# A change to a kernel

A Trainium2 kernel in raw Bass. Each change is traced through the code before it is run; then its result is given, and at the end why.

## The inputs

From the reference program:

~~~python
kernel_name = 'mk_gnn_resnorm_d2_gnn_r16_10d177'
~~~

The reference program's inputs, by name, type and shape:

~~~text
x: float32 [6250, 128]
src: int32 [206250]
dst: int32 [206250]
edge_type_4: int32 [206250]
edge_weight: float32 [206250]
L0_gnn_W1: float32 [4, 128, 128]
L0_gnn_b1: float32 [128]
L0_gnn_W2: float32 [4, 128, 128]
L0_gnn_b2: float32 [128]
L0_gnn_W3: float32 [4, 128, 128]
L0_gnn_b3: float32 [128]
L1_gnn_W: float32 [128, 128]
L1_gnn_att_src: float32 [2, 64]
L1_gnn_att_dst: float32 [2, 64]
L1_gnn_bias: float32 [128]
~~~

## The kernel

This version passes the check below. Parts that the changes do not touch are left out, as marked.

~~~python
from contextlib import ExitStack
import concourse.bass as bass
from concourse import mybir
F32, BF16 = mybir.dt.float32, mybir.dt.bfloat16
I32, U32, U16 = mybir.dt.int32, mybir.dt.uint32, mybir.dt.uint16
ALU = mybir.AluOpType
ACT = mybir.ActivationFunctionType
AX = mybir.AxisListType
P = 128
N_NODES, D, N_EDGES, N_TYPES, HEADS = 6250, 128, 206250, 4, 2
HC = D // HEADS
NB = -(-N_NODES // P)
# ... lines 13 to 18 left out
HIST = 26
BW = NB + 1
PARTS = 4
MARK = 1 << 13
GROUPS = [slice(g * 8, min((g + 1) * 8, SPAN)) for g in range(4)]
HALVES = [slice(0, 16), slice(16, SPAN)]
# ... lines 25 to 31 left out
        most = (N_EDGES + NB * (per - 1)) // per
# ... lines 33 to 38 left out
ROW = HEADS * (HC + 1) + HEADS
GAT_W = ROW + HEADS
C = 7
CHUNKS = [slice(c * C, (c + 1) * C) for c in range(NB // C)]
# ... lines 43 to 57 left out
GP = 4
SLOT_SHIFT = (GP * D).bit_length() - 1
# ... lines 60 to 62 left out
ADDS = GRP.steps + 1
DONE_FROM = (3 * CSTEPS + CCOLS) // GP
BATCHES = [range(0, 1)] + [range(n + 1, n + 1 + GP) for n in range(0, NB - 1, GP)]
NBATCH = len(BATCHES)
# ... lines 67 to 73 left out
assert GP * (DONE_FROM + 1) == 3 * CSTEPS + CCOLS + 1 and DONE_FROM + NBATCH < GRP.steps and NB % GP == 1
# ... lines 75 to 81 left out
    def at(self, lag, times=1, plus=0):
        c = (self.base + lag) * times + plus
        return c if self.i is None else self.i * (self.plan.ring * times) + c
# ... lines 85 to 87 left out
def run_steps(eng, plan, behind, ahead, body, last=0):
# ... lines 89 to 97 left out
def wait_apart(eng, sem, value, count):
    eng.wait_ge(sem, value)
    eng.sem_inc(count, 1)
# ... lines 101 to 111 left out
def gnn_kernel(nc, x, src, dst, etype, weight, w1, b1, w2, b2, w3, b3, w_gat, att_src, att_dst,
               bias_gat, out):
    ctx = ExitStack()
    with ctx:
        def sb(name, shape, dt=F32, scope=ctx):
            return scope.enter_context(nc.sbuf_tensor(name, shape, dt))
# ... lines 118 to 123 left out
        gcn_tables = [nc.dram_tensor(f"gcn_table{n}", [NB * P * N_TYPES, D], F32).ap() for n in range(2)]
        gat_table = nc.dram_tensor("gat_table", [NB * P + 1, ROW], F32).ap()
        iota = sb("iota", [P, P])
        iota_b = sb("iota_b", [P, P], BF16)
        ident = sb("ident", [P, P])
        ident_b = sb("ident_b", [P, P], BF16)
        before_b = sb("before_b", [P, P], BF16)
        ones_b = sb("ones_b", [P, P], BF16)
        before = sb("before", [P, P])
        ones = sb("ones", [P, P])
        zeros = sb("zeros", [P, NBINS], BF16)
        w_all = sb("w_all", [P, 3, N_TYPES * D])
        w_att = sb("w_att", [P, D])
        w_row = sb("w_row", [P, GAT_W])
        first_idx = sb("first_idx", [P, TURN], U32)
        first_sel = sb("first_sel", [RB, TURN])
        pad_row = sb("pad_row", [1, ROW])
        att_tmp = sb("att_tmp", [P, 2, D])
        bias = sb("bias", [P, 4, D])
        att = sb("att", [P, 2, D])
        inv_deg = sb("inv_deg", [P, NB])
        deg_mask = sb("deg_mask", [P, NB])
        falls_i = sb("falls_i", [1, 1], I32)
        gcn_at = sb("gcn_at", [33, ALL_GROUPS, GP + 1], I32)
        gat_block = sb("gat_block", [1, GAT.groups], I32)
        gat_at = sb("gat_at", [1, GAT.groups, 2], I32)
        gat_need = sb("gat_need", [1, GAT_GROUPS], I32)
        gat_base = sb("gat_base", [P, GAT.groups])
        xs = sb("xs", [P, NB, D])
        nodeT = sb("nodeT", [P, GP, P])
        node = nodeT[:, 2:GP, :]
        rows = sb("rows", [P, 4, N_TYPES * D])
        tile_col = sb("tile_col", [RB, CH * 4])
        iota_n = sb("iota_n", [P, CSTEPS])
        sort = ExitStack()
        src_i = sb("src_i", [P, COLS], I32, sort)
        w_f = sb("w_f", [P, COLS], F32, sort)
        dst_f = sb("dst_f", [P, COLS], F32, sort)
        src_hi = sb("src_hi", [P, COLS, 2], BF16, sort)
# ... lines 163 to 177 left out
        most = sb("most", [BW, 1], F32, sort)
# ... lines 179 to 223 left out
        pair_stage = [sb(f"pair_stage{n}", [P, SPAN], dt, tail)
                      for n, dt in (("src", I32), ("dst", F32))]
        tail.close()
        sort.close()
        loaded = ExitStack()
        sel = sb("sel", [RB, CH * 4, CCOLS], F32, loaded)
        loaded.close()
        acc_all = sb("acc", [P, NB + GP - 1, GAT_W])
        acc = acc_all[:, 0:NB, :]
        loaded = ExitStack()
        tiles = sb("tiles", [RB, CH * 4, P * PARTS], BF16, loaded)
        field = sb("field", [RB, 2, 3, 4 * P], F32, loaded)
        part_u = sb("part_u", [RB, 3, 4 * P], U16, loaded)
        loaded.close()
        z = sb("z", [P, NB, D])
# ... lines 239 to 244 stand in the diff
        rec_lo = sb("rec_lo", [P, SLOT_TILES], F32, gcn_scope)
        rec_w = sb("rec_w", [P, SLOT_TILES], F32, gcn_scope)
        g_rows = sb("g_rows", [P, RING, D], F32, gcn_scope)
        listing = ExitStack()
        row_no = sb("row_no", [33, CSTEPS], F32, listing)
        row_i = sb("row_i", [33, CSTEPS], I32, listing)
        place_no = sb("place_no", [33, 2, CSTEPS], F32, listing)
        listing.close()
        g_hot = sb("g_hot", [P, 3, GP, P], F32, gcn_scope)
        gcn_scope.close()
        T, R = GAT.tiles, GAT.ring
        e_dst = sb("e_dst", [P, R, T])
        a_lo = sb("a_lo", [P, R, T])
        a_roll = sb("a_roll", [P, ROLL, T, ROW])
        a_rows = sb("a_rows", [P, R, T, ROW])
# ... lines 260 to 273 left out
        bank = [ctx.enter_context(nc.psum_tensor(f"bank{k}", [P, 512], F32)) for k in range(4)]
# ... lines 275 to 277 left out
        s_in = {n: sem(f"s_in_{n}") for n in ("src", "dst", "type", "weight", "x", "w", "bias", "next")}
# ... lines 279 to 297 left out
        s_land, s_ghot, s_gpe, s_gadd = (sem(n) for n in ("s_land", "s_ghot", "s_gpe", "s_gadd"))
        s_z = [sem(f"s_z{l}") for l in range(4)]
        s_tT = sem("s_tT")
        s_tc = sem("s_tc")
# ... lines 302 to 304 left out
        s_ln, s_ln2 = sem("s_ln"), sem("s_ln2")
        s_row = sem("s_row")
        s_third, s_added = sem("s_third"), sem("s_added")
# ... lines 308 to 326 left out
        acc_v = acc[:, :, 0:HEADS * (HC + 1)].rearrange("p b (h c) -> p b h c", h=HEADS)
        def sums_of(j):
            return bank[(2, 3, 5)[j % 3]]
        def spread(ap, shape):
            return ap.to_broadcast(shape)
        def product_bank(b):
            return bank[(1, 6, 7)[b % 3]][:, :]
        def turned(n):
            width = len(BATCHES[n])
            return nodeT[:, 0:width, :].rearrange("p b e -> p (b e)"), bank[4][:, 0:width * P]
        def turns(layer, n):
            return NB + (layer - 1) * NBATCH + n
# ... lines 339 to 346 left out
        def _(sp):
# ... lines 348 to 359 left out
            sp.dma_start(xs[:, 0:FULL, :],
                         x[0:FULL * P, :].rearrange("(b p) f -> p b f", p=P)).then_inc(s_in["x"], 16)
            sp.dma_start(xs[0:REST, FULL, :], x[FULL * P:, :]).then_inc(s_in["x"], 16)
# ... lines 363 to 366 left out
            for l, b in enumerate((b1, b2, b3, bias_gat)):
                sp.dma_start(bias[:, l, :], b.partition_broadcast(P)).then_inc(s_in["bias"], 16)
            for l, a in enumerate((att_src, att_dst)):
                sp.dma_start(att[:, l, :], a.rearrange("h c -> (h c)").partition_broadcast(P)
                             ).then_inc(s_in["bias"], 16)
# ... lines 372 to 388 left out
            def write_table(layer, table):
                for b in range(NB):
                    k = b % 4
                    sp.wait_ge(s_tr, layer * NB + b + 1)
                    width = table.shape[1]
# ... lines 394 to 413 left out
            for c, cs in enumerate(CHUNKS):
                sp.wait_ge(s_one, c + 1)
                sp.dma_start(gat_table[0:NB * P, :].rearrange("(b p) w -> p b w", p=P)[:, cs, :], acc[:, cs, 0:ROW]
                             ).then_inc(s_gtw, 16)
            dst_groups = by_dst[1][0:EDGES_PAD, 0].rearrange("(g p t) -> p g t", p=P, t=T)
            def body(q):
                if q.live(2):
# ... lines 421 to 423 left out
                    sp.dma_start(e_dst[:, q.slot(2), :].unsqueeze(1), dst_groups[:, bass.ds(group, 1), :]
                                 ).then_inc(s_el[q.slot(2)], 16)
                if q.live(0):
# ... lines 427 to 431 left out
                    sp.dma_start(a_rows[:, q.slot(0), :, :].rearrange("p t k -> p (t k)").unsqueeze(1),
# ... lines 433 to 435 left out
            for c, cs in enumerate(CHUNKS):
                sp.wait_ge(s_fin, c + 1)
                if c == len(CHUNKS) - 1:
                    sp.wait_ge(s_last, 1)
                full = min(cs.stop, FULL)
                sp.dma_start(out[cs.start * P:full * P, :].rearrange("(b p) f -> p b f", p=P),
                             xs[:, cs.start:full, :]).then_inc(s_out, 16)
            sp.dma_start(out[FULL * P:, :], xs[0:REST, FULL, :]).then_inc(s_out, 16)
            sp.wait_ge(s_out, 16 * (len(CHUNKS) + 1))
        @block.gpsimd
        def _(pool):
# ... lines 447 to 452 left out
            nc.gpsimd.affine_select(out=ident[:, :], in_=ones[:, :], compare_op=ALU.is_equal, fill=0.0,
# ... lines 454 to 478 left out
            def place_all(first_op, key, cols, starts_at):
# ... lines 480 to 493 left out
                with pool.Fori(0, BW) as i:
# ... lines 495 to 511 left out
                    done(nc.gpsimd.tensor_tensor(others[:, 1, :], others[:, 0, :], below[:, :], ALU.mult), i)
# ... lines 513 to 520 left out
                    done(nc.gpsimd.tensor_tensor(got[:, :], got[:, :], mine[:, 0:width], ALU.mult), i)
# ... lines 522 to 532 left out
            with pool.If(fell < 1):
                pool.sem_inc(s_paired, 1)
            with pool.Else():
# ... lines 536 to 546 left out
                for c in range(CH):
                    cols = slice(c * CCOLS, (c + 1) * CCOLS)
# ... lines 549 to 561 left out
                place_all(ops, dst_hi[:, :, 0], slice(0, COLS), None)
# ... lines 563 to 576 left out
                pool.sem_inc(s_paired, 1)
            def pass_landed(layer, n):
# ... lines 579 to 581 left out
                pool.sem_inc(s_land, tiles_n)
# ... lines 583 to 611 left out
            for c, cs in enumerate(CHUNKS):
                pool.wait_ge(s_tr, 3 * NB + (c + 1) * C)
                nc.gpsimd.memset(acc_v[:, cs, :, HC:], 1.0).then_inc(s_one, 1)
            pool.wait_ge(s_gtw, 16 * (len(CHUNKS) + 1))
# ... lines 616 to 632 left out
        def _(act):
# ... lines 634 to 636 left out
            nc.scalar.copy(dst_hi[:, :, :], spread(tmp_f[:, :].bitcast(I32).unsqueeze(2), two)).then_inc(s_wide, 1)
            act.wait_ge(s_key, 2)
            nc.scalar.copy(src_hi[:, :, :], spread(src_lo[:, :].unsqueeze(2), two)).then_inc(s_wide, 1)
            act.wait_ge(s_wide, 2)
            for c in range(CH):
                cols = slice(c * CCOLS, (c + 1) * CCOLS)
                for b in range(1, BW + 1):
# ... lines 644 to 646 left out
                    nc.scalar.activation(vals[:, n % 2, 0:CCOLS], src_hi[:, cols, 0], ACT.Relu,
                                         bias=iota[:, b:b + 1], scale=-1.0,
                                         accum_out=fewer[:, c, b + 1:b + 2]).then_inc(s_fewer, 1)
            act.wait_ge(s_sqrt, 1)
            nc.scalar.sqrt(inv_deg[:, :], inv_deg[:, :]).then_inc(s_sqrt, 1)
            act.wait_ge(s_z[0], 1)
            act.wait_ge(s_in["x"], 32)
            def span_body(q):
                if q.live(-1):
                    act.wait_ge(s_sums, q.at(-1, 2, 2))
                    nc.scalar.copy(packed[:, :], bank[4][:, 0:PARTS * BW]).then_inc(s_packed, 1)
                if of_block(q, -2):
# ... lines 659 to 662 left out
                    nc.scalar.activation(rows[:, q.slot(-2), :], bank[5][:, :], ACT.Copy,
                                         scale=inv_deg[:, bass.ds(b, 1)]).then_inc(s_tr, 1)
                if q.live(2):
# ... lines 666 to 668 left out
                    for g, cs in enumerate(GROUPS):
                        act.wait_ge(s_lower, q.at(2, len(GROUPS), g + 1))
                        n = cs.stop - cs.start
                        nc.scalar.copy(ranked[:, w, cs, :].rearrange("p c b -> p (c b)"),
                                       bank[g][:, 0:n * BW]).then_inc(s_ranked, 1)
                if q.live(1):
# ... lines 675 to 680 left out
                    nc.scalar.copy(val2[:, w, :, :, :],
                                   spread(vals[:, :, span].rearrange("p v c -> p c v").unsqueeze(3),
                                          [P, SPAN, PARTS, 2])).then_inc(s_val2, 1)
                if q.live(-1):
                    act.wait_ge(s_turned, q.at(-1, 1, 1))
                    if q.live(-5):
                        act.wait_ge(s_wrote, q.at(-5, 16, 16))
                    nc.scalar.copy(run[:, q.slot(-1), :].rearrange("p (e k) -> p k e", k=PARTS),
                                   bank[7][0:BW, :].rearrange("p (k e) -> p k e", k=PARTS)
                                   ).then_inc(s_run, 1)
                if of_block(q, -1):
                    act.wait_ge(s_tT, q.at(-1, 1, 1))
                    nc.scalar.copy(nodeT[:, q.slot(-1) % 2, :], bank[6][:, P:2 * P]).then_inc(s_tc, 1)
                if of_block(q, 0):
                    nc.scalar.copy(node[:, q.slot(0) % 2, :].unsqueeze(1), xs[:, bass.ds(q.at(0), 1), :]
                                   ).then_inc(s_node, 1)
            run_steps(act, SORT, 6, 3, span_body)
            for c in range(CH):
                steps = slice(c * CSTEPS, (c + 1) * CSTEPS)
                for n, plane in ((1, rec_lo), (2, rec_w)):
                    act.wait_ge(s_flip, 3 * c + n + 1)
# ... lines 702 to 711 stand in the diff
                    nc.scalar.copy(acc[:, b, :], product_bank(b)[:, 0:GAT_W]).then_inc(s_tr, 1)
            def end_layer(layer):
                def rows_of(n):
                    for b in BATCHES[n]:
                        act.wait_ge(s_tm, (layer + 1) * NB + b + 1)
                        act.wait_ge(s_tw[b % 4], 16 * (tw_before(layer + 1, b % 4) + b // 4))
                        nc.scalar.activation(rows[:, b % 4, :], product_bank(b), ACT.Copy,
                                             scale=inv_deg[:, b:b + 1]).then_inc(s_tr, 1)
# ... lines 720 to 736 stand in the diff
                if q.live(2):
                    act.wait_ge(sa["max"], q.at(2, 1, 1))
                    nc.scalar.activation(a_hotT[:, q.slot(2) % 2, :, :], wide[:, q.slot(2) % 2, 0, :, :],
                                         ACT.Identity, bias=1.0, scale=1.0 / BIG).then_inc(sa["hotT"], 1)
                if q.live(4):
                    j, w = q.slot(4), q.slot(4) % 2
                    act.wait_ge(sa["miss"], q.at(4, 1, 1))
                    nc.scalar.activation(a_hot[:, j, :, :], a_miss[:, j % 4, :, :], ACT.Identity,
                                         bias=1.0, scale=-1.0)
                    if q.live(2):
                        act.wait_ge(sa["T"], q.at(2, 1, 1))
                    act.wait_ge(s_ag[j], q.landed(4))
                    for t in range(T):
                        for h in range(HEADS):
                            last = nc.scalar.activation(
                                a_cand[:, w, h, t, :], a_miss[:, j % 4, t, :], ACT.Identity, scale=-BIG,
                                bias=a_rows[:, j, t, ROW - HEADS + h:ROW - HEADS + h + 1])
# ... lines 754 to 756 left out
                    nc.scalar.activation(a_scale[:, q.slot(2), :], a_drop[:, q.slot(2), :], ACT.Exp
                                         ).then_inc(sa["scale"], 1)
                if q.live(0):
                    act.wait_ge(sa["e3"], q.at(0, 1, 1))
                    if q.live(-1):
                        act.wait_ge(sa["msg"], q.at(-1, 1, 1))
                    nc.scalar.activation(p_ps[:, q.slot(0), :, :], a_l[:, q.slot(0), :, :], ACT.Exp
                                         ).then_inc(sa["p"], 1)
            run_steps(act, GAT, 2, 5, body)
            act.wait_ge(s_den, 1)
            for c in DIVIDED:
                for b in range(c * C, (c + 1) * C):
                    for h in range(HEADS):
                        half = acc_v[:, b, h, 0:HC]
                        last = nc.scalar.activation(half, half, ACT.Copy, scale=z[:, b, h:h + 1])
# ... lines 772 to 778 stand in the diff
                        last = nc.scalar.activation(xs[:, b, :], xs[:, b, :], ACT.Identity,
                                                    scale=mv[:, b, 1:2], bias=mv[:, b, 0:1])
                    last.then_inc(s_fin, 1)
        @block.tensor
        def _(pe):
            pe.wait_ge(s_const, 2)
            pe.wait_ge(s_hot, 1)
            nc.tensor.matmul(bank[1][:, 256:256 + BW], lo_hot[:, 0, 0, :], zeros[:, 0:BW],
                             start=True, stop=False).then_inc(s_cnt, 1)
            with pe.Fori(0, COLS // (2 * HIST)) as i:
                for h in range(2):
                    pe.wait_ge(s_hot, i * 2 + h + 1)
                    for c in range(HIST):
                        last = nc.tensor.matmul(bank[1][:, 256:256 + BW], lo_hot[:, h, c, :],
                                                hi_hot[:, h, c, :], start=False, stop=False,
)
# ... lines 795 to 842 left out
            def body(q):
                if q.live(3):
# ... lines 845 to 847 left out
                    if of_block(q, -2):
                        pe.wait_ge(s_tc, q.at(-2, 1, 1))
# ... lines 850 to 852 left out
                if q.live(2):
                    pe.wait_ge(s_first, q.at(2, 1, 1))
                    for g, cs in enumerate(GROUPS):
                        if q.live(1):
                            pe.wait_ge(s_ranked, q.at(1, len(GROUPS), g + 1))
                        n = cs.stop - cs.start
                        flat = bank[g][:, 0:n * BW]
                        nc.tensor.matmul(flat, before_b[:, :],
                                         hot[:, q.slot(2), cs, :].rearrange("p c b -> p (c b)"),
                                         start=True, stop=False)
                        for i, c in enumerate(range(cs.start, cs.stop)):
                            last = nc.tensor.matmul(bank[g][:, i * BW:(i + 1) * BW],
                                                    starts[:, q.slot(2) % 2, c:c + 1].to_broadcast([BW, P]),
                                                    ident_b[0:BW, 0:BW], start=False,
                                                    stop=(c == cs.stop - 1))
# ... lines 868 to 877 left out
                if q.live(0):
                    for h, cs in enumerate(HALVES):
                        pe.wait_ge(s_pv, q.at(0, 2, h + 1))
                        for n, c in enumerate(range(cs.start, cs.stop)):
# ... lines 882 to 885 left out
                if of_block(q, -1):
# ... lines 887 to 889 left out
                    nc.tensor.transpose(bank[6][:, P:2 * P], node[:, q.slot(-1) % 2, :], ident[:, :]
                                        ).then_inc(s_tT, 1)
                if of_block(q, -1):
                    pe.wait_ge(s_tc, q.at(-1, 1, 1))
# ... lines 894 to 913 left out
            for c in range(CH):
# ... lines 915 to 917 left out
                for n in range(3):
# ... lines 919 to 921 left out
                    skip = TURN if use == 0 else 0
                    if use >= 8:
                        before_c, before_n = divmod(use - 8, 3)
                        if before_n == 0:
                            pe.wait_ge(s_idx, before_c + 1)
                        else:
                            pe.wait_ge(s_rec, 2 * before_c + before_n)
                    for k in range(4):
                        part = field[:, c % 2, n, k * P:(k + 1) * P]
                        if n == 0:
                            last = nc.tensor.matmul(ps[:, skip:CCOLS], part, sel[:, 4 * c + k, skip:],
                                                    start=(k == 0), stop=(k == 3))
                        else:
                            last = nc.tensor.transpose(ps[:, k * RB:(k + 1) * RB], part, ident[0:RB, 0:RB])
                    last.then_inc(s_flip, 1)
# ... lines 937 to 947 stand in the diff
                    if layer == 2 and n == 0:
                        pe.wait_ge(s_row, 1)
                    weights = w_all[:, layer + 1, :] if layer < 2 else w_row[:, :]
                    for i, b in enumerate(BATCHES[n]):
                        if b >= 3:
                            pe.wait_ge(s_tr, (layer + 1) * NB + b - 2)
                        nc.tensor.matmul(product_bank(b)[:, 0:weights.shape[1]], nodeT[:, i, :], weights,
                                         start=True, stop=True).then_inc(s_tm, 1)
                def body(q):
                    if not q.live(0):
                        return
                    n = q.base - DONE_FROM if q.i is None else -1
                    if n == NBATCH and layer < 2:
                        products(n - 1)
                    add_up(q, ahead.pop() if n >= 1 else places_of(q))
                    if 0 <= n < NBATCH:
# ... lines 964 to 971 left out
                def places_of(q):
                    _, values = nc.values_load_multi_w_load_instructions(
                        gcn_at[32:33, bass.ds(q.at(0), 1), :].rearrange("p g k -> p (g k)"),
                        engines=(mybir.EngineType.PE,), min_val=0, max_val=(RING - 1) * GP * D,
                        skip_runtime_bounds_check_because="a slot of the ring, and a block less its group's first")
                    return values
                def add_up(q, values):
                    j = q.slot(0)
                    tile = values[GP] & TILE_MASK
                    if q.live(-3) or layer:
                        pe.wait_ge(s_gadd, q.at(-3, 1, ADDS * layer + 2))
                    nc.tensor.matmul(sums_of(j)[:, :], zeros[0:1, 0:1].to_broadcast([1, P]),
                                     zeros[0:1, 0:1].to_broadcast([1, GP * D]), start=True, stop=False)
                    pe.wait_ge(s_ghot, q.at(0, 1, GRP.steps * layer + 1))
                    pe.wait_ge(s_land, tile + (CH * CCOLS * layer + 1))
                    for k in range(GP):
                        slot, place = values[k] >> SLOT_SHIFT, values[k] & (GP - 1) * D
                        last = nc.tensor.matmul(sums_of(j)[:, bass.ds(place, D)], g_hot[:, j % 3, k, :],
# ... lines 990 to 992 left out
                run_steps(pe, GRP, 3, 0, body, NBATCH + 1)
# ... lines 994 to 997 left out
            def body(q):
                if q.live(3):
# ... lines 1000 to 1003 left out
                    for h in range(HEADS):
                        for t in range(T):
                            last = nc.tensor.transpose(wide[:, w, h, t, :], a_cand[:, w, h, t, :],
                                                       ident[:, :])
# ... lines 1008 to 1019 left out
                    pe.wait_ge(sa["pair"], q.at(2, 1, 1))
                    pe.wait_ge(sa["hotT"], q.at(2, 1, 1))
                    for t in range(T):
                        last = nc.tensor.matmul(node_ps(j)[:, t * 4:(t + 1) * 4], a_hotT[:, j % 2, t, :],
                                                a_pair[:, j, :], start=True, stop=True)
                    last.then_inc(sa["node"], 1)
            run_steps(pe, GAT, 2, 5, body)
        @block.vector
        def _(dve):
            V = nc.vector
            chain = Chain(dve, s_chain)
            V.memset(src_i[:, LAST_COLS:], PAD_NODE).then_inc(s_fill, 1)
            V.memset(dst_i[:, LAST_COLS:], PAD_NODE).then_inc(s_fill, 1)
            V.memset(type_i[:, LAST_COLS:], 0).then_inc(s_fill, 1)
            V.memset(w_f[:, LAST_COLS:], 0.0).then_inc(s_fill, 1)
            V.memset(xs[:, FULL, :], 0.0).then_inc(s_fill, 1)
# ... lines 1036 to 1041 stand in the diff
            def one_hot(out, key, table):
                rows_n, width = out.shape[1], out.shape[2]
                shape = [P, rows_n, width // 2, 2]
                return V.tensor_tensor(out.rearrange("p c (k j) -> p c k j", j=2),
                                       spread(table[:, 0:width].rearrange("p (k j) -> p k j", j=2).unsqueeze(1), shape),
                                       spread(key.unsqueeze(2), shape), ALU.is_equal)
            dve.wait_ge(s_const, 2)
            V.tensor_copy(ident_b[:, :], ident[:, :])
            V.tensor_copy(before_b[:, :], before[:, :])
            chain(V.tensor_copy(ones_b[:, :], ones[:, :]))
            two = [P, COLS, 2]
            dve.wait_ge(s_in["dst"], 48)
            low = dst_f[:, :].bitcast(I32)
            V.tensor_scalar(tmp_f[:, :].bitcast(I32), dst_i[:, :], 7, None, ALU.logical_shift_right
                            ).then_inc(s_key, 1)
            chain(V.tensor_scalar(low, dst_i[:, :], P - 1, None, ALU.bitwise_and))
            chain(V.tensor_copy(dst_lo[:, :, :], spread(low.unsqueeze(2), two)))
            dve.wait_ge(s_wide, 1)
            def hots(i, h):
                cs = bass.ds(i * (2 * HIST) + h * HIST, HIST)
                one_hot(lo_hot[:, h, :, :], dst_lo[:, cs, :], iota_b)
                one_hot(hi_hot[:, h, :, :], dst_hi[:, cs, :], iota_b).then_inc(s_hot, 1)
# ... lines 1064 to 1073 left out
            dve.sem_inc(s_plan, 1)
            chain(V.tensor_scalar(inv_deg[:, :], deg_f[:, :], 1.0, None, ALU.max))
            chain(V.tensor_scalar(deg_mask[:, :], deg_f[:, :], 0.0, None, ALU.is_gt))
            dve.wait_ge(s_fewer, CH * BW)
            dve.sem_inc(s_sqrt, 1)
            chain(V.memset(fewer[:, :, 0:2], 0.0))
            chain(V.scalar_tensor_tensor(src_count[:, :, :], fewer[:, :, 1:BW + 1], -2.0, fewer[:, :, 0:BW],
                                         ALU.mult, ALU.add))
            chain(V.tensor_tensor(src_count[:, :, :], src_count[:, :, :], fewer[:, :, 2:], ALU.add))
            dve.sem_inc(s_count, 1)
# ... lines 1084 to 1093 left out
            dve.sem_inc(s_plan, 1)
            dve.wait_ge(s_counted, 1)
            chain(V.tensor_copy(block_n[:, :], bank[6][0:BW, 0:CH]))
            dve.sem_inc(s_count, 1)
            dve.wait_ge(s_sqrt, 2)
            chain(V.reciprocal(inv_deg[:, :], inv_deg[:, :]))
            chain(V.tensor_tensor(inv_deg[:, :], inv_deg[:, :], deg_mask[:, :], ALU.mult))
            dve.sem_inc(s_z[0], 1)
            chain(V.tensor_copy(dst_f[:, :], dst_i[:, :]))
            dve.sem_inc(s_dst, 1)
# ... lines 1104 to 1110 left out
            dve.sem_inc(s_plan, 1)
# ... lines 1112 to 1115 left out
            chain(V.scalar_tensor_tensor(block_at[:, :], bin_at[:, :], float(P), bank[7][0:BW, 0:CH],
                                         ALU.mult, ALU.add))
# ... lines 1118 to 1125 left out
            def plan_groups():
                dve.wait_ge(s_planned, 3)
                chain(V.tensor_scalar(gat_base[:, :], bank[0][:, 0:GAT.groups], float(P), -float(P), ALU.mult, ALU.add))
# ... lines 1129 to 1137 left out
            def code_sources():
                chain(V.scalar_tensor_tensor(type_i[:, :], type_i[:, :], float(P), top, ALU.mult, ALU.add))
                chain(V.tensor_scalar(src_lo[:, :], src_i[:, :], P - 1, MARK, ALU.bitwise_and, ALU.bitwise_or))
                chain(V.tensor_tensor(codes[:, 2, :], type_i[:, :], src_lo[:, :], ALU.add))
                dve.sem_inc(s_vals, 1)
            V.memset(most[:, :], 0.0).then_inc(s_at, 1)
            def body(q):
                k3, w3, w1, w0 = q.slot(3), q.slot(3) % 2, q.slot(1) % 2, q.slot(0) % 2
                def weigh(h):
                    cs = HALVES[h]
                    n = cs.stop - cs.start
                    shape = [P, n, PARTS, BW // 2, 2]
                    return V.tensor_tensor(
                        v_hot[:, h, 0:n, :, :].rearrange("p c v (k j) -> p c v k j", j=2),
                        spread(hot[:, q.slot(0), cs, :].rearrange("p c (k j) -> p c k j", j=2).unsqueeze(2), shape),
                        spread(val2[:, w0, cs, :, :].unsqueeze(3), shape), ALU.mult).then_inc(s_pv, 1)
                def put(h):
                    cs = HALVES[h]
                    n = cs.stop - cs.start
                    if q.live(-1):
                        dve.wait_ge(s_sums, q.at(-1, 2, h + 1))
                    one_hot(p_hot[:, h, 0:n, :], pos[:, w0, cs, :], iota_b)
                if q.live(1):
                    dve.wait_ge(s_keys, q.at(1, 1, 1))
                    dve.wait_ge(s_ranked, q.at(1, len(GROUPS), len(GROUPS)))
                    V.tensor_tensor(picked[:, :, :], ranked[:, w1, :, :], hot[:, q.slot(1), :, :], ALU.mult
# ... lines 1164 to 1208 left out
                if q.live(1):
                    dve.wait_ge(s_pos, q.at(1, 3, 3))
                    V.tensor_copy(pos[:, w1, :, :], spread(pos_f[:, w1, :].unsqueeze(2), [P, SPAN, 2])
# ... lines 1212 to 1229 left out
            chain(V.tensor_tensor(start_diag[:, :, :], spread(ident[0:BW, 0:BW].unsqueeze(1), [BW, CH, BW]),
                                  spread(block_at[:, :].unsqueeze(2), [BW, CH, BW]), ALU.mult))
            dve.sem_inc(s_count, 1)
# ... lines 1233 to 1241 left out
            dve.sem_inc(s_tiled, 1)
# ... lines 1243 to 1245 left out
            dve.sem_inc(s_count, 1)
            dve.wait_ge(s_counted, 4)
            chain(V.tensor_copy(falls_i[:, :], bank[3][0:1, 0:1]))
            dve.sem_inc(s_list, 1)
# ... lines 1250 to 1253 left out
            dve.sem_inc(s_starts, 1)
# ... lines 1255 to 1260 left out
            chain(V.scalar_tensor_tensor(idx, idx, float(N_TYPES), part_0[:, :], ALU.mult, ALU.add))
            dve.sem_inc(s_field0, 1)
# ... lines 1263 to 1265 left out
            dve.wait_ge(s_in["bias"], 96)
# ... lines 1267 to 1270 left out
            chain(V.tensor_tensor(att_tmp[:, :, :], spread(w_att[:, :].unsqueeze(1), [P, 2, D]),
                                  att[:, :, :], ALU.mult))
# ... lines 1273 to 1275 left out
            dve.sem_inc(s_row, 1)
# ... lines 1277 to 1283 left out
            def decode(c):
                code = tiles[:, 4 * c:4 * c + 4, :].rearrange("p s (e k) -> p k (s e)", k=PARTS).bitcast(U16)
                idx, lo, w = (field[:, c % 2, n, :] for n in range(3))
                rest = slice(0 if c else P, 4 * P)
# ... lines 1288 to 1294 left out
                chain(V.scalar_tensor_tensor(idx[:, rest], idx[:, rest], float(N_TYPES), part_u[:, 0, rest],
                                             ALU.mult, ALU.add))
                dve.sem_inc(s_field, 1)
# ... lines 1298 to 1303 left out
                dve.sem_inc(s_field, 1)
# ... lines 1305 to 1316 left out
            def list_tiles(c):
# ... lines 1318 to 1322 left out
                chain(V.tensor_scalar(at, begun_blocks[32:33, c, :], float(D), None, ALU.mult))
                chain(V.tensor_tensor(by_group(off), by_group(at),
                                      spread(by_group(at)[:, :, 0:1], [1, CSTEPS // GP, GP]), ALU.subtract))
                dve.sem_inc(s_count, 1)
                chain(V.tensor_scalar(row, row, float(c * CCOLS + CCOLS - 1), None, ALU.min))
                chain(V.tensor_scalar(turn, row, 705.0, None, ALU.mult))
                V.tensor_copy(groups_of[:, c, :, GP], by_group(row)[:, :, GP - 1])
                chain(V.tensor_scalar(turn, turn, 16, None, ALU.logical_shift_right))
                chain(V.scalar_tensor_tensor(at, turn, -float(RING), row, ALU.mult, ALU.add))
                chain(V.scalar_tensor_tensor(groups_of[:, c, :, 0:GP], by_group(at), float(GP * D), by_group(off),
                                             ALU.mult, ALU.add))
# ... lines 1334 to 1337 left out
            chain(V.tensor_scalar(gat_block[:, :], gat_base[0:1, :], 1.0 / P, None, ALU.mult))
# ... lines 1339 to 1343 left out
            dve.sem_inc(s_count, 1)
# ... lines 1345 to 1350 left out
            def blocks_of(ap):
                _, values = nc.values_load_multi_w_load_instructions(
                    ap, engines=(mybir.EngineType.DVE,), min_val=0, max_val=NB - 1,
                    skip_runtime_bounds_check_because="a count of 1 to NB begun blocks, less one")
                return values
            def layer_gcn(layer):
                adds = ADDS * layer
                V.memset(acc_all[:, :, 0:D], 0.0).then_inc(s_gadd, 1)
                blocks = []
                def hot(q):
                    if q.live(2):
# ... lines 1362 to 1364 left out
                        for k in range(GP):
                            step = bass.ds(q.at(2, GP, k), 1)
                            last = V.tensor_scalar(g_hot[:, j, k, :], iota_ps, rec_lo[:, step], rec_w[:, step],
                                                   ALU.is_equal, ALU.mult)
                        last.then_inc(s_ghot, 1)
                def body(q):
                    n = q.base - DONE_FROM if q.i is None else -1
                    if layer < 2 or not 0 <= n < NBATCH:
                        hot(q)
                    if q.live(0):
                        j = q.slot(0)
                        if j % 3 == 0:
                            blocks[:] = blocks_of(gcn_at[0:1, bass.ds(q.at(0), 3), 0])
                        dve.wait_ge(s_gpe, q.at(0, 1, GRP.steps * layer + 1))
                        dst_ap = acc_all[:, bass.ds(blocks[j % 3], GP), 0:D]
# ... lines 1380 to 1430 stand in the diff
                chain(V.reciprocal(mv[:, bs, 1], mv[:, bs, 1]))
                chain(V.scalar_tensor_tensor(mv[:, bs, 0], mv[:, bs, 0], -1.0, mv[:, bs, 1],
                                             ALU.mult, ALU.mult))
                dve.sem_inc(s_third, 1)
            for layer in range(3):
                layer_gcn(layer)
            chain(V.tensor_tensor(xs[:, :, :], xs[:, :, :], spread(bias[:, 3, :].unsqueeze(1), [P, NB, D]),
                                  ALU.add))
            dve.wait_ge(s_tr, 3 * NB + NB)
            V.tensor_copy(state[:, :, 0, :], acc[:, :, ROW - HEADS:ROW])
            chain(V.tensor_copy(state[:, :, 1, :], acc[:, :, ROW:]))
            first = z[:, :, 0:HEADS]
            chain(V.tensor_tensor(first, state[:, :, 0, :], state[:, :, 1, :], ALU.add))
            chain(V.scalar_tensor_tensor(state[:, :, 2, :], first, 0.2, first, ALU.mult, ALU.max))
            dve.sem_inc(sa["add"], 1)
            def body(q):
                m, e, h, j, k = q.slot(2), q.slot(0), q.slot(4), q.slot(-1), q.slot(-2)
                def miss(n):
                    ts = slice(2 * n, 2 * n + 2)
                    return V.tensor_tensor(a_miss[:, h % 4, ts, :], spread(iota_ps.unsqueeze(1), [P, 2, P]),
                                           spread(a_lo[:, h, ts].unsqueeze(2), [P, 2, P]), ALU.not_equal)
# ... lines 1452 to 1463 left out
                if q.live(2):
                    dve.wait_ge(sa["max"], q.at(2, 1, 1))
                    V.tensor_tensor(top_src, top_src, a_max[:, m, :].unsqueeze(1), ALU.max
# ... lines 1467 to 1472 left out
                if q.live(2):
                    dve.wait_ge(sa["m1"], q.at(2, 1, 1))
                    V.tensor_tensor(a_sum[:, m, :].unsqueeze(1), top_src, a_dst, ALU.add
                                    ).then_inc(sa["m2"], 1)
                if q.live(0):
                    dve.wait_ge(sa["e1"], q.at(0, 1, 1))
                    V.scalar_tensor_tensor(a_l[:, e, :, :], a_z[:, e, :, :], 0.2, a_z[:, e, :, :],
                                           ALU.mult, ALU.max).then_inc(sa["e2"], 1)
                if q.live(4):
                    miss(1).then_inc(sa["miss"], 1)
                if q.live(2):
                    dve.wait_ge(sa["m2"], q.at(2, 1, 1))
                    V.scalar_tensor_tensor(a_top[:, m, :], a_sum[:, m, :], 0.2, a_sum[:, m, :],
                                           ALU.mult, ALU.max).then_inc(sa["m3"], 1)
# ... lines 1487 to 1490 left out
                if q.live(2):
                    dve.wait_ge(sa["m3"], q.at(2, 1, 1))
                    V.tensor_tensor(a_drop[:, m, :].unsqueeze(1), top, a_top[:, m, :].unsqueeze(1),
                                    ALU.subtract).then_inc(sa["m4"], 1)
                if q.live(-1):
                    dve.wait_ge(sa["p"], q.at(-1, 1, 1))
                    V.scalar_tensor_tensor(
                        a_msg[:, j % 2, :, :].rearrange("p t (h c) -> p t h c", h=HEADS),
                        spread(p_ps[:, j, :, :].unsqueeze(3), [P, T, HEADS, HC + 1]), 1.0,
                        a_rows[:, j, :, 0:ROW - HEADS].rearrange("p t (h c) -> p t h c", h=HEADS),
                        ALU.min, ALU.mult).then_inc(sa["msg"], 1)
                if q.live(2):
                    dve.wait_ge(sa["m4"], q.at(2, 1, 1))
                    V.tensor_scalar(top, a_top[:, m, :].unsqueeze(1), 1.0, None, ALU.mult
                                    ).then_inc(sa["m5"], 1)
                if q.i is None and q.base == GAT.steps:
                    dve.wait_ge(sa["add"], q.at(-2, 1, 1))
# ... lines 1508 to 1514 stand in the diff
                    return V.scalar_tensor_tensor(part, part, a_scale[:, k, h:h + 1],
                                                  pv_ps(k)[:, hs].unsqueeze(1), ALU.mult, ALU.add)
                if q.live(-2):
                    dve.wait_ge(sa["scale"], q.at(-2, 1, 1))
                    dve.wait_ge(sa["pv"], q.at(-2, 1, 1))
                    if q.live(1):
                        dve.wait_ge(sa["node"], q.at(1, 1, 1))
                    dve.wait_ge(sa["add"], q.at(-2, 1, 1))
                    add(0)
                if q.live(2):
                    dve.wait_ge(sa["m5"], q.at(2, 1, 1))
                    V.tensor_scalar(a_pair[:, m, :].unsqueeze(1), dst_top, 1.0, None, ALU.mult
                                    ).then_inc(sa["pair"], 1)
                if q.live(-2):
                    add(1).then_inc(sa["add"], 1)
# ... lines 1530 to 1534 left out
            def quotients(bs):
                den = z[:, bs, 0:HEADS]
                chain(V.tensor_scalar(den, acc_v[:, bs, :, HC], 1e-16, None, ALU.add))
                chain(V.reciprocal(den, den))
            def divide(cs):
                for b in range(cs.start, cs.stop):
                    for h in range(HEADS):
                        half = xs[:, b, h * HC:(h + 1) * HC]
                        last = V.scalar_tensor_tensor(half, acc_v[:, b, h, 0:HC], z[:, b, h:h + 1], half,
                                                      ALU.mult, ALU.add)
                chain(last)
            run_steps(dve, GAT, 2, 5, body)
            dve.wait_ge(sa["add"], GAT.steps + 1)
            quotients(slice(NB - C, NB))
            for c in range(1, len(CHUNKS) + 1):
                if c < len(CHUNKS):
                    cs = CHUNKS[c]
                    if c in DIVIDED:
                        dve.wait_ge(s_divided, c - DIVIDED[0] + 1)
                        xs_v = xs[:, cs, :].rearrange("p b (h c) -> p b h c", h=HEADS)
# ... lines 1555 to 1561 stand in the diff
                chain(V.scalar_tensor_tensor(mv[:, cs, 0], mv[:, cs, 0], -1.0, mv[:, cs, 1],
                                             ALU.mult, ALU.mult))
                dve.sem_inc(s_den, 1)
            for b in range(NB - DVE_LAST, NB):
                last = V.tensor_scalar(xs[:, b, :], xs[:, b, :], mv[:, b, 1:2], mv[:, b, 0:1], ALU.mult, ALU.add)
            last.then_inc(s_last, 1)
_INS = ["x", "src", "dst", "edge_type_4", "edge_weight", "L0_gnn_W1", "L0_gnn_b1", "L0_gnn_W2",
        "L0_gnn_b2", "L0_gnn_W3", "L0_gnn_b3", "L1_gnn_W", "L1_gnn_att_src", "L1_gnn_att_dst",
        "L1_gnn_bias"]
def kernel(**inputs):
    import numpy as _np
    import concourse.bacc as _bacc
    from concourse import mybir as _mybir
    from concourse.bass_utils import run_bass_kernel_spmd as _run
    nc = _bacc.Bacc("TRN2", target_bir_lowering=False, num_devices=1)
    arrays, args = {}, []
    for name in _INS:
        a = _np.ascontiguousarray(inputs[name])
        arrays[f"in_{name}"] = a
        args.append(nc.dram_tensor(f"in_{name}", a.shape, _mybir.dt.from_np(a.dtype),
                                   kind="ExternalInput").ap())
    out = nc.dram_tensor("out_x", (N_NODES, D), F32, kind="ExternalOutput").ap()
# ... lines 1584 to 1586 left out
~~~

## The check

Each version is built for the chip and then run in the instruction-level simulator with its race detector on. The run must end, and the outputs must be finite and agree with the reference within bounds. A version can fail by a data race, a semaphore race, a deadlock, NaN or inf, wrong values, a read of memory that it has not written, or a refusal by the build. The simulator fills memory that was never written with NaN and refuses most reads of bytes that still belong to an earlier tile. The race detector takes semaphore waits and drains, with what follows from them, as order. Queue order serves between TensorE's matmuls and transposes, except in the row-tile case below; on another engine it does not order a compute instruction's write after an earlier compute instruction's read, whatever the distance. It also counts as data races, when nothing orders them, two engines on one PSUM bank and 32-partition quadrant, reads included; two matmuls from different row tiles of one tiling mode into one bank and quadrant; and two Pool instructions in which different Q7 cores both read or both write the same 16 partitions, the cores being counted from each operand's start partition. A wait on an engine's compute instruction covers its earlier compute instructions. Most reads of SBUF or PSUM bytes last written under another tensor's name are refused, padding included.

## Change 1, to the kernel above

~~~diff
--- before.py
+++ after.py
@@ -239,6 +239,7 @@
         part_0 = sb("part_0", [RB, P], U16)
         stats = sb("stats", [P, NB, 6])
         mv = sb("mv", [P, NB, 2])
+        eps = sb("eps", [P, 2])
         src_plane = sb("src_plane", [P, GAT_GROUPS * GAT.tiles], I32)
         gcn_scope = ExitStack()
         rec_idx = sb("rec_idx", [P, CH * CCOLS], U32, gcn_scope)
@@ -702,10 +703,10 @@
                     nc.scalar.copy(plane[:, steps], plane_bank(c, n)[:, 0:CSTEPS]).then_inc(s_rec, 1)
             act.wait_ge(s_rec, 2 * CH)
             act.wait_ge(s_count, 9)
-            def ln_sqrt(n, blocks):
+            def ln_sqrt(n, blocks, constant):
                 cs = slice(blocks.start, blocks.stop)
                 act.wait_ge(s_ln, n + 1)
-                nc.scalar.sqrt(mv[:, cs, 1], mv[:, cs, 1]).then_inc(s_ln2, 1)
+                nc.scalar.activation(mv[:, cs, 1], mv[:, cs, 1], ACT.Sqrt, bias=constant).then_inc(s_ln2, 1)
             def gat_rows(n):
                 for b in BATCHES[n]:
                     act.wait_ge(s_tm, 3 * NB + b + 1)
@@ -720,17 +721,18 @@
                 for n in range(NBATCH + 1):
                     if n >= 1 and layer < 2:
                         rows_of(n - 1)
-                    if n >= 1 and layer == 2:
-                        act.wait_ge(s_tT, turns(3, n - 1) + 1)
-                        nc.scalar.copy(*turned(n - 1)).then_inc(s_tc, 1)
-                        gat_rows(n - 1)
+                    if n < NBATCH and layer < 2:
+                        act.wait_ge(s_tT, turns(layer + 1, n) + 1)
+                        nc.scalar.copy(*turned(n)).then_inc(s_tc, 1)
                     if n < NBATCH and layer == 2:
-                        ln_sqrt(n, BATCHES[n])
+                        ln_sqrt(n, BATCHES[n], eps[:, 0:1])
                         act.wait_ge(s_third, n + 1)
                         for b in BATCHES[n]:
                             last = nc.scalar.activation(xs[:, b, :], xs[:, b, :], ACT.Identity,
                                                         scale=mv[:, b, 1:2], bias=mv[:, b, 0:1])
                         last.then_inc(s_added, 1)
+                    if n >= 1 and layer == 2:
+                        gat_rows(n - 1)
             for layer in range(3):
                 end_layer(layer)
             def body(q):
@@ -772,7 +774,7 @@
                 last.then_inc(s_divided, 1)
             for c in range(len(CHUNKS) + 1):
                 if c < len(CHUNKS):
-                    ln_sqrt(NBATCH + c, CHUNKS[c])
+                    ln_sqrt(NBATCH + c, CHUNKS[c], eps[:, 1:2])
                 if c >= 1:
                     act.wait_ge(s_den, 1 + c)
                     for b in range((c - 1) * C, min(c * C, NB - DVE_LAST)):
@@ -937,11 +939,15 @@
             def sum_gcn(layer):
                 ahead = []
                 def turn(n):
-                    pe.wait_ge(s_z[layer + 1], BATCHES[n].stop)
+                    if layer < 2:
+                        pe.wait_ge(s_z[layer + 1], BATCHES[n].stop)
+                    else:
+                        pe.wait_ge(s_added, n + 1)
                     if n:
                         pe.wait_ge(s_tc, turns(layer + 1, n - 1) + 1)
+                    source = z if layer < 2 else xs
                     for i, b in enumerate(BATCHES[n]):
-                        last = nc.tensor.transpose(bank[4][:, i * P:(i + 1) * P], z[:, b, :], ident[:, :])
+                        last = nc.tensor.transpose(bank[4][:, i * P:(i + 1) * P], source[:, b, :], ident[:, :])
                     last.then_inc(s_tT, 1)
                 def products(n):
                     pe.wait_ge(s_tc, turns(layer + 1, n) + 1)
@@ -1036,6 +1042,8 @@
             V.memset(pads[0][:, :], PAD_NODE)
             V.memset(pads[1][:, :], float(PAD_NODE)).then_inc(s_fill, 1)
             V.memset(dst_next[:, :], PAD_NODE).then_inc(s_fill, 1)
+            V.memset(eps[:, 0:1], 16.0 * 1e-5)
+            V.memset(eps[:, 1:2], 1e-5)
             V.memset(zeros[:, :], 0.0).then_inc(s_fill, 1)
             def pairs(ap, shape):
                 return spread(ap.unsqueeze(2), shape)
@@ -1380,51 +1388,44 @@
                         dve.wait_ge(s_gadd, q.at(0, 1, adds + 1))
                         V.tensor_tensor(dst_ap, dst_ap, sums_of(j).rearrange("p (k d) -> p k d", k=GP), ALU.add
                                         ).then_inc(s_gadd, 1)
+                        if 0 <= n < NBATCH:
+                            dve.wait_ge(s_gadd, q.at(0, 1, adds + 2))
+                            next_z(layer, slice(BATCHES[n].start, BATCHES[n].stop))
                         if layer == 2 and 1 <= n <= NBATCH:
                             masked(n - 1)
                         if 0 <= n < NBATCH:
-                            dve.wait_ge(s_gadd, q.at(0, 1, adds + 2))
-                            next_z(layer, slice(BATCHES[n].start, BATCHES[n].stop))
                             if layer < 2:
-                                dve.wait_ge(s_tT, turns(layer + 1, n) + 1)
-                                V.tensor_copy(*turned(n)).then_inc(s_tc, 1)
                                 if n == NBATCH - 1:
                                     chain(V.scalar_tensor_tensor(xs[:, :, :], xs[:, :, :], 1.0 if layer else 5.0,
                                                                  z[:, :, :], ALU.mult, ALU.add))
                             else:
-                                ln_stats(BATCHES[n], 16.0 * 1e-5)
+                                ln_stats(BATCHES[n])
                                 hot(q)
                                 third(n)
                 run_steps(dve, GRP, 3, 2, body, NBATCH + 1)
                 dve.wait_ge(s_gadd, adds + ADDS)
             def next_z(layer, bs):
-                shape = [P, bs.stop - bs.start, D]
-                chain(V.tensor_tensor(z[:, bs, :], acc[:, bs, 0:D],
-                                      spread(inv_deg[:, bs].unsqueeze(2), shape), ALU.mult))
-                chain(V.tensor_tensor(z[:, bs, :], z[:, bs, :],
-                                      spread(bias[:, layer, :].unsqueeze(1), shape), ALU.add))
+                for b in range(bs.start, bs.stop):
+                    last = V.scalar_tensor_tensor(z[:, b, :], acc[:, b, 0:D], inv_deg[:, b:b + 1],
+                                                  bias[:, layer, :], ALU.mult, ALU.add)
+                chain(last)
                 chain(V.scalar_tensor_tensor(z[:, bs, :], z[:, bs, :], 0.01, z[:, bs, :],
                                              ALU.mult, ALU.max))
                 if layer < 2:
-                    dve.sem_inc(s_z[layer + 1], shape[1])
+                    dve.sem_inc(s_z[layer + 1], bs.stop - bs.start)
                 else:
                     chain(V.tensor_tensor(xs[:, bs, :], xs[:, bs, :], z[:, bs, :], ALU.add))
-            def ln_stats(blocks, eps):
+            def ln_stats(blocks):
                 for b in blocks:
                     last = V.bn_stats(stats[:, b, :], xs[:, b, :])
                 chain(last)
                 for b in blocks:
                     last = V.bn_aggr(mv[:, b, :], stats[:, b, :])
-                chain(last)
-                var = mv[:, blocks.start:blocks.stop, 1]
-                chain(V.tensor_scalar(var, var, eps, None, ALU.add))
-                dve.sem_inc(s_ln, 1)
+                last.then_inc(s_ln, 1)
             def masked(n):
-                bs = slice(BATCHES[n].start, BATCHES[n].stop)
-                dve.wait_ge(s_added, n + 1)
-                chain(V.scalar_tensor_tensor(z[:, bs, :], xs[:, bs, :], 0.0, xs[:, bs, :],
-                                             ALU.not_equal, ALU.mult))
-                dve.sem_inc(s_z[3], len(BATCHES[n]))
+                to, of = turned(n)
+                dve.wait_ge(s_tT, turns(3, n) + 1)
+                V.scalar_tensor_tensor(to, of, 0.0, of, ALU.not_equal, ALU.mult).then_inc(s_tc, 1)
             def third(n):
                 bs = slice(BATCHES[n].start, BATCHES[n].stop)
                 dve.wait_ge(s_ln2, n + 1)
@@ -1508,7 +1509,7 @@
                     quotients(slice(0, NB - C))
                     dve.sem_inc(s_den, 1)
                     divide(CHUNKS[0])
-                    ln_stats(range(C), 1e-5)
+                    ln_stats(range(C))
                 def add(h):
                     hs = slice(h * (HC + 1), (h + 1) * (HC + 1))
                     part = acc[:, bass.ds(b2, 1), hs]
@@ -1555,7 +1556,7 @@
                         chain(V.tensor_tensor(xs_v, xs_v, acc_v[:, cs, :, 0:HC], ALU.add))
                     else:
                         divide(cs)
-                    ln_stats(range(cs.start, cs.stop), 1e-5)
+                    ln_stats(range(cs.start, cs.stop))
                 cs = CHUNKS[c - 1]
                 dve.wait_ge(s_ln2, NBATCH + c)
                 chain(V.reciprocal(mv[:, cs, 1], mv[:, cs, 1]))
~~~

### Trace

1. The diff, hunk by hunk.
   - `eps = sb("eps", [P, 2])` is new SBUF, 8 bytes a partition, declared after `mv`.
   - `ln_sqrt` becomes an ACT Sqrt with `bias=constant`, and still increments s_ln2.
   - `end_layer`: layers 0 and 1 copy bank 4 to nodeT on ACT (s_tT, s_tc). Layer 2 passes `eps[:, 0:1]` and calls `gat_rows(n - 1)` last.
   - The final norm passes `eps[:, 1:2]`.
   - PE `turn`: layer 2 waits s_added and transposes `xs`.
   - DVE start: two memsets of `eps`.
   - DVE layer body: `next_z` moves up, and the layer<2 turned copy goes.
   - `next_z` fuses the scale and bias per block. `ln_stats` drops the eps add and puts s_ln on the last `bn_aggr`.
   - `masked` reads bank 4, writes nodeT and increments s_tc.
   - Two `ln_stats` calls lose their second argument.

2. s_tc and s_tT, layers 0 and 1. ACT waits `turns(layer + 1, n) + 1` on s_tT, copies, and increments s_tc. DVE used to do this under the same values. With NB = 49 and NBATCH = 13, layer 0 batch 0 needs s_tT ≥ 50, batch 12 needs 62, and layer 1 batch 0 needs 63. In trip n ACT runs `rows_of(n-1)` before copy n. `rows_of(n-1)` needs s_tm from `products(n-1)`, which needs copy n-1, made one trip earlier. For n = 3, `rows_of(2)` takes blocks 5..8. PE's product for block b waits s_tr for block b-3, which ACT gives in block order. The PE placement of `turn` and `products` inside the body is left out except for `products(n-1)` at NBATCH; no cycle shows.

3. s_tc, layer 2. Increments pass from ACT to DVE: `masked(n)` waits `turns(3, n) + 1` on s_tT, and PE's `turn(n)` waits `turns(3, n-1) + 1` on s_tc. Could increments of the two engines mix? `turn(0)` of layer 2 waits s_added ≥ 1, which comes after ACT has finished `end_layer(1)`. One increment for each turn alternates with PE, so each value has one source. This closes.

4. Layer 2 cycle. Trip n on DVE: `next_z`, then `masked(n-1)`, `ln_stats(n)`, `hot`, `third(n)`. `masked(n-1)` needs PE's turn n-1, which needs s_added ≥ n, given by ACT in trip n-1 after s_third ≥ n. The increments of s_third and s_added belong to the previous trip. ACT's trip n gives s_ln2 and s_added before `gat_rows(n-1)`. The printed waits form no cycle.

5. `next_z`. The input is `acc[:, b, 0:D]`, the scalar `inv_deg[:, b:b+1]` is [P,1] and `bias[:, layer, :]` is [P,128], all in SBUF. The blocks are disjoint, and `chain(last)` precedes the read of z. Values agree with the former multiply and add. In layer 2, writing z beside PE is harmless because PE now reads xs.

6. `ln_stats`. s_ln fires on completion of the last `bn_aggr`, which covers the earlier ones. ACT then computes sqrt(var + bias), with the default scale, in place. Batch n passes 16e-5 and the last norm 1e-5, the constants DVE added before. The arithmetic agrees, provided eps holds them.

7. `masked` operands. `turned(n)` returns nodeT in SBUF and `bank[4][:, 0:width * P]` in PSUM. The instruction is `V.scalar_tensor_tensor(to, of, 0.0, of, ALU.not_equal, ALU.mult)`, so both tensor inputs are PSUM. The Trainium skill's PSUM page says that a VectorE instruction may take at most one tensor input from PSUM, and that the second reads as zeros with no error. Then each product is `mask * 0` and nodeT is zero: a fault of values, or of the build if it checks this. The skill does not say that the build refuses it. This stays open as a second fault.

8. Who holds the bytes of `eps` at its first read? The stack of scopes decides. `sort = ExitStack()` opens after `iota_n`. `src_i`, `w_f`, `dst_f`, `src_hi` and the left-out ones up to `most` enter it, and `sort.close()` frees them. Then acc, z, part_0, stats, mv and eps are laid over those bytes. Their sizes: ROW = 2·65 + 2 = 132 and GAT_W = 134, so acc is 52·134·4 = 27872. z is 25088, part_0 with RB columns by 128 U16 is 256, stats is 1176 and mv is 392. eps starts about 54784 bytes above the base of the sort area, before padding.

9. Does the sort area reach that far? COLS covers 206250/128, so it is at least 1612, and one [P, COLS] 4-byte buffer is at least 6448 bytes. The four printed ones take 25792. The sort also uses dst_i, type_i, tmp_f, src_lo, dst_lo and dst_hi (pairs), and `vals`. `lo_hot` alone is 2·26·128·2 = 13312, and `v_hot` at 2·16·4·50·2 is 12800. Even with some aliasing these exceed 55 KB. Their declarations are left out, so which buffer lies at 54784 is not known, but the area passes that point.

10. Time order. The memsets `V.memset(eps[:, 0:1], 16.0 * 1e-5)` and `V.memset(eps[:, 1:2], 1e-5)` stand beside the fills of `pads` and `dst_next`, at the start of the DVE queue. The whole sort runs afterwards and writes its own buffers over those bytes. The first read of eps is `ln_sqrt(0, BATCHES[0], eps[:, 0:1])` in layer 2. No printed line rewrites eps in between. The older neighbours stats and mv are written only after the sort, so they never met this. The read finds bytes last written under another tensor's name.

11. Could it show earlier as a race? If the buffer there is filled by an input DMA, that write is unordered with the memset. If it is filled by compute after waits on DVE, it is ordered. The declarations are left out, so this is only possible.

12. Order of the faults. `ln_sqrt(0)` in layer 2 comes before `masked(0)`, which runs a trip later, so the eps read is met before the two-PSUM-input instruction unless the build objects. The forecast is a refused read of `eps`, whose bytes a sort buffer has overwritten; a race at the memset and a build refusal of `masked` are the lesser possibilities.

Verdict before the run: it reads memory that it has not written, or goes out of bounds (chance of passing: 7 in 100).

### Result

The version was refused by the build.

~~~text
AssertionError: scalar_tensor_tensor: in0 and in1 cannot both be in PSUM; an instruction reads at most one non-scalar input from PSUM (copy one to SBUF first)
  line 1405, in layer_gcn: run_steps(dve, GRP, 3, 2, body, NBATCH + 1)
  line 97, in run_steps: body(Step(plan, q))
  line 1395, in body: masked(n - 1)
  line 1428, in masked: V.scalar_tensor_tensor(to, of, 0.0, of, ALU.not_equal, ALU.mult).then_inc(s_tc, 1)
~~~

## Trying a fix

Step 7 found this fault: line 1428 in `masked`, reached from line 1395, passes the PSUM view `of` as both in0 and in1. One must come from SBUF. Steps 8 to 10 likely also hold: sort buffers overwrite `eps` after its early memsets, so those move too.

~~~diff
--- before.py
+++ after.py
@@ -1043,6 +1043,4 @@
             V.memset(pads[1][:, :], float(PAD_NODE)).then_inc(s_fill, 1)
             V.memset(dst_next[:, :], PAD_NODE).then_inc(s_fill, 1)
-            V.memset(eps[:, 0:1], 16.0 * 1e-5)
-            V.memset(eps[:, 1:2], 1e-5)
             V.memset(zeros[:, :], 0.0).then_inc(s_fill, 1)
             def pairs(ap, shape):
@@ -1400,4 +1398,7 @@
                                                                  z[:, :, :], ALU.mult, ALU.add))
                             else:
+                                if n == 0:
+                                    V.memset(eps[:, 0:1], 16.0 * 1e-5)
+                                    V.memset(eps[:, 1:2], 1e-5)
                                 ln_stats(BATCHES[n])
                                 hot(q)
@@ -1426,5 +1427,6 @@
                 to, of = turned(n)
                 dve.wait_ge(s_tT, turns(3, n) + 1)
-                V.scalar_tensor_tensor(to, of, 0.0, of, ALU.not_equal, ALU.mult).then_inc(s_tc, 1)
+                chain(V.tensor_copy(to, of))
+                V.scalar_tensor_tensor(to, to, 0.0, of, ALU.not_equal, ALU.mult).then_inc(s_tc, 1)
             def third(n):
                 bs = slice(BATCHES[n].start, BATCHES[n].stop)
~~~

The copy puts in0 in SBUF, `chain` orders it before the masking, and s_tc still rises once, after the last bank 4 read. The `eps` memsets now follow the sort and precede the `bn_aggr` that raises s_ln, so ACT's wait covers them; no space is added. The left-out PE order of `turn` and `products` is the main risk, since nodeT and the s_tT waits depend on it. Chance of passing: 84 in 100.

The patched version passed the check.

The pass confirms that one PSUM input is accepted once the copy puts in0 in SBUF; the patched version was not run on a chip. That cures the refused operand pair and keeps `masked` after the transpose, at the price of one more VectorE instruction and a chained wait. The moved `eps` memsets were not tested alone, and "sort buffers overwrite `eps`" is a guess at left-out declarations. Declaring `eps` before `sort = ExitStack()` would also keep it off the sort buffers, if SBUF has the room.

## Why change 1 failed

The rule that decides is the limit of one PSUM tensor input to a VectorE instruction, which the builder asserts and the Trainium skill's PSUM page also states. Two views of the same bytes are still two inputs. Before the change `masked` read `xs` twice, from SBUF, and wrote `z`; ACT's `nc.scalar.copy(*turned(n - 1))`, with a single tensor input, was what read bank 4 in layer 2.

On a chip. The build refuses this version, so no program exists and nothing reaches a chip.

The trace in hindsight. Step 7 quoted the right instruction and the right rule, then left it open as "a second fault". Step 12 ranked it below the read of `eps`, reasoning by run order: "`ln_sqrt(0)` in layer 2 comes before `masked(0)`". That order counts only in a run. The operand pair is tested while the kernel is built, and the check lists a refusal by the build among the ways to fail. Both operands are visible in `turned` and `masked`, so step 7 should have ranked above any fault met at run time.

Step 1 counts two `ln_stats` calls that lose their second argument; the diff shows three, the one in the layer body included. The possible fault in `eps`, in steps 8 to 11, was not run alone. Step 8 calls RB the columns of `part_0`; in `[RB, P]` it is the partition count, and the 256 bytes a partition stand. Step 9 rests on "Even with some aliasing these exceed 55 KB", an estimate over declarations that are mostly left out, so step 10's certainty that sort buffers overwrite those bytes was too strong. The patched version leaves the declaration of `eps` where it was and moves its memsets to layer 2, after the sort, so its pass does not show whether the early memsets would have failed.

To carry over. When a change makes a VectorE instruction read PSUM, for example a matmul or transpose result, resolve every tensor input to its memory and count those in PSUM: outside the `MATCH_VALUE_LOAD` pairs that the PSUM page exempts, two is an illegal operand pair, even if both are one view. A pointer scalar does not count. Rank such a fault, which the build can refuse, ahead of faults that need the kernel to run.
